# A change to a kernel

A Trainium2 kernel in raw Bass. Each change is traced through the code before it is run; then its result is given, and at the end why.

## The inputs

The reference program's inputs, by name, type and shape:

~~~text
x: float32 [1024, 128]
src: int32 [32768]
dst: int32 [32768]
edge_attr_64: float32 [32768, 64]
L0_gnn_mW1: float32 [320, 256]
L0_gnn_mb1: float32 [256]
L0_gnn_mW2: float32 [256, 256]
L0_gnn_mb2: float32 [256]
L0_gnn_mW3: float32 [256, 128]
L0_gnn_mb3: float32 [128]
L0_gnn_uW1: float32 [384, 256]
L0_gnn_ub1: float32 [256]
L0_gnn_uW2: float32 [256, 256]
L0_gnn_ub2: float32 [256]
L0_gnn_uW3: float32 [256, 128]
L0_gnn_ub3: float32 [128]
L1_gnn_W: float32 [128, 128]
L1_gnn_b: float32 [128]
~~~

## The kernel

This version passes the check below. Parts that the changes do not touch are left out, as marked.

~~~python
from contextlib import ExitStack
import concourse.bass as bass
from concourse import mybir
P = 128
ALU = mybir.AluOpType
ACT = mybir.ActivationFunctionType
F32 = mybir.dt.float32
F32R = mybir.dt.float32r
BF16 = mybir.dt.bfloat16
F16 = mybir.dt.float16
# ... lines 11 to 17 stand in the diff
    ED = edge_attr_t.shape[0]
    H = mW2.shape[0]
    NC = N // P
    KH = H // P
    GT = 4
    GE = GT * P
    GROUPS = TILES // GT
    HB = 512
    NH = N // HB
    HC = NC // NH
    halves_by_m = [(n, m) for n in range(NH) for m in range(KH)]
    VT = 10
    NW = 32
    WD = N // NW
    WK = WD * NC
    KR, KN, KP = 3, 86, 88
    MORE = NW * -(-TILES // VT)
# ... lines 35 to 43 stand in the diff
        def sem(name):
            return ctx.enter_context(nc.semaphore(name))
        bank = [ctx.enter_context(nc.psum_tensor(f"bank{i}", [P, HB], F32)) for i in range(8)]
        acc_bank = bank[0:2]
        z1t_bank = bank[4:6]
        z2_bank = [bank[3], bank[6]]
        msg_bank = bank[7]
        tab_bank = [bank[2], bank[3], bank[0], bank[1]]
# ... lines 52 to 56 left out
        agg_bank = bank[0:4]
# ... lines 58 to 67 stand in the diff
        u1_sb = sb("u1_sb", [P, 3, H])
# ... lines 69 to 76 left out
        ident = sb("ident", [P, P])
# ... lines 78 to 93 stand in the diff
        low_f = sb("low_f", [P, TILES + PAD])
        key_f = sb("key_f", [P, TILES + PAD])
# ... lines 96 to 101 stand in the diff
        back_iota = sb("back_iota", [NW, TILES])
        node_0 = sb("node_0", [NW, 1])
        upto = sb("upto", [NW, NW])
        end_mm = sb("end_mm", [P, 2, 2])
# ... lines 106 to 115 left out
        ct_sb = sb("ct_sb", [P, NC, N])
# ... lines 117 to 121 left out
        deg_in = sb("deg_in", [P, NC])
# ... lines 123 to 128 stand in the diff
        m_hi = sb("m_hi", [P, 2, GT, D], F32R)
        m_lo = sb("m_lo", [P, 2, GT, D], F32R)
        inc = sb("inc", [P, GT, N], F32R)
# ... lines 132 to 134 left out
        w1_hi, w1_lo = inc[:, 1, 0:2 * H], inc[:, 1, 2 * H:4 * H]
# ... lines 136 to 143 stand in the diff
        tail_sb = oh_key[:, :, :, :, :].rearrange("p h t r n -> p (h t r n)").bitcast(F32)
        y_sb = tail_sb[:, 0:N].rearrange("p (c d) -> p c d", c=NC)
        o_sb = tail_sb[:, N:2 * N].rearrange("p (c d) -> p c d", c=NC)
        splits = [
# ... lines 148 to 153 stand in the diff
        ld_idx = sem("ld_idx")
        ld_w1 = sem("ld_w1")
        ld_w = sem("ld_w")
        consts_pool = sem("consts_pool")
# ... lines 158 to 166 left out
        w_lo_ready = sem("w_lo_ready")
        xb_ready = sem("xb_ready")
# ... lines 169 to 177 stand in the diff
        ends_turned = sem("ends_turned")
# ... lines 179 to 193 left out
        into_ready = sem("into_ready")
# ... lines 195 to 203 stand in the diff
        h1_lo_ready = sem("h1_lo_ready")
        z2_psum = sem("z2_psum")
# ... lines 206 to 209 left out
        dist_ready = sem("dist_ready")
        inc_ready = sem("inc_ready")
        scattered = sem("scattered")
# ... lines 213 to 230 left out
        out_ready = sem("out_ready")
# ... lines 232 to 238 stand in the diff
        LAST_W = 2 * (NW - 2) + 1
# ... lines 240 to 243 left out
        FIRST = -2
# ... lines 245 to 251 stand in the diff
        @block.sync
        def _(sp):
            sp.dma_start(x_sb[:, :, :], x.rearrange("(c p) d -> p c d", p=P)).then_inc(ld_x, 16)
# ... lines 255 to 262 stand in the diff
                (ub1_sb[:, :], ub1_cols),
# ... lines 264 to 274 left out
            for to, frm in loads:
                sp.dma_start(to, frm).then_inc(ld_w, 16)
            def load_edges(g, b):
# ... lines 278 to 293 stand in the diff
                sp.dma_start(out[rows, :].rearrange("(c p) d -> p c d", p=P),
                             o_sb[:, 2 * pair:2 * pair + 2, :]).then_inc(stored, 16)
            sp.wait_ge(stored, 16 * NC // 2)
        @block.gpsimd
        def _(pool):
            steps = [0]
            def step(ins):
                steps[0] += 1
                ins.then_inc(pool_step, 1)
                pool.wait_ge(pool_step, steps[0])
            nc.gpsimd.iota(iota_f[:, :], pattern=[[1, N]], base=0, channel_multiplier=0,
                           allow_small_or_imprecise_dtypes=True).then_inc(consts_pool, 1)
            nc.gpsimd.iota(minus_base[:, :], pattern=[[-WK, NW]], base=0, channel_multiplier=0,
                           allow_small_or_imprecise_dtypes=True).then_inc(consts_pool, 1)
# ... lines 308 to 313 stand in the diff
            nc.gpsimd.affine_select(out=upto[:, :], in_=upto[:, :], compare_op=ALU.is_ge, fill=0.0,
                                    base=0, pattern=[[1, NW]], channel_multiplier=-1).then_inc(consts_pool, 1)
            step(nc.gpsimd.memset(ident[:, :], 0.0))
            nc.gpsimd.affine_select(out=ident[:, :], in_=ident[:, :], compare_op=ALU.not_equal, fill=1.0,
# ... lines 318 to 358 stand in the diff
                    mm = nc.tensor.transpose(bank[4][:, half * P:(half + 1) * P], dst_f[:, half * P:(half + 1) * P], ident[:, :])
                mm.then_inc(ends_turned, 1)
            def spread_ends():
# ... lines 362 to 369 stand in the diff
            def turn_starts():
# ... lines 371 to 410 left out
            def update_of_node(k):
# ... lines 412 to 418 stand in the diff
                pairs = [x.rearrange("p (b a n) -> p b a n", a=2, n=PAIR_ATT)
# ... lines 420 to 424 left out
                for w, x in ((u_node_hi, 1), (u_node_lo, 1), (u_node_hi, 2)):
                    for a in range(2):
                        mm = nc.tensor.matmul(pairs[0][:, :, a, :], w[:, 1, part], pairs[x][:, :, 1 - a, :],
                                              start=False, stop=(w is u_node_hi and x == 2), skip_group_check=True)
# ... lines 429 to 449 stand in the diff
                wait(pe, h2_ready, 2 * g + m - 1)
                parts = [(w, a, k) for w, a in ((w2_hi, h1_hi), (w2_lo, h1_hi), (w2_hi, h1_lo)) for k in range(KH)]
                for n, (w, a, k) in enumerate(parts):
                    mm = nc.tensor.matmul(z2_bank[m][:, :], w[:, k, m * P:(m + 1) * P], a[:, b, k, :],
                                          start=(n == 0), stop=(n == len(parts) - 1))
                mm.then_inc(z2_psum, 1)
            def messages(g):
                pe.wait_ge(h2_ready, 2 * g + 2)
                wait(pe, m_lo_ready, g)
                for t in range(GT):
                    for k in range(KH):
                        mm = nc.tensor.matmul(msg_bank[:, t * D:(t + 1) * D], h2_sb[:, k, t * P:(t + 1) * P],
                                              w3_sb[:, k, :], start=(t == 0 and k == 0), stop=(k == KH - 1),
                                              skip_group_check=True)
                mm.then_inc(m_psum, 1)
            def scatter(g, b, t):
                if t == 0:
                    pe.wait_ge(m_lo_ready, g + 1)
                pe.wait_ge(inc_ready, GT * g + (t + 1))
                for part in (m_hi, m_lo):
                    for n in range(NH):
                        mm = nc.tensor.matmul(acc_bank[n][:, :], part[:, b, t, :], inc[:, t, n * HB:(n + 1) * HB],
                                              start=(is_first(g) and t == 0 and part is m_hi), stop=False,
                                              skip_group_check=True)
                mm.then_inc(scattered, 1)
# ... lines 475 to 504 left out
            def group(g, b, i):
                now, nxt, past = exists(g), exists(g + 1), exists(g - 1)
                if now:
                    second_layer(g, b, 0)
                    second_layer(g, b, 1)
                more = isinstance(g, int) and g == LAST_W + 1
                if more:
                    scatter(g - 1, 1 - b, 0)
# ... lines 513 to 523 stand in the diff
                    window(i + 1)
                if past:
                    scatter(g - 1, 1 - b, 1)
                    scatter(g - 1, 1 - b, 2)
                    scatter(g - 1, 1 - b, 3)
            turn_starts()
# ... lines 530 to 536 stand in the diff
                    pe.wait_ge(sum_ready[n], 1)
                nc.tensor.matmul(u1_bank[n][m][:, :], u1_sb[:, 1, m * P:(m + 1) * P], sum_t[:, n * HB:(n + 1) * HB],
                                 start=True, stop=True).then_inc(u1_psum, 1)
            def update_second(n, m):
                if m == 0:
                    pe.wait_ge(u1_ready, KH * (n + 1))
# ... lines 543 to 589 left out
        def _(act):
# ... lines 591 to 593 left out
            for whole, hi, lo in splits[0:W1_SPLITS]:
                nc.scalar.copy(hi, whole).then_inc(w_hi_ready, 1)
            for n in range(NH):
# ... lines 597 to 612 stand in the diff
                nc.scalar.activation(h1_hi[:, b, k, :], z1t_bank[k][:, :], ACT.Relu).then_inc(h1_hi_ready, 1)
            def relu_second(g, m):
# ... lines 615 to 624 stand in the diff
                nc.scalar.copy(m_hi[:, b, :, :].rearrange("p t d -> p (t d)"), msg_bank[:, :]).then_inc(m_hi_ready, 1)
            def group(g, b, i):
                now, nxt, past = exists(g), exists(g + 1), exists(g - 1)
                if now:
                    relu_second(g, 0)
                if past:
                    distance(g - 1, 2)
                if now:
                    relu_second(g, 1)
                if nxt:
                    relu_first(g + 1, 1 - b, 0)
                if past:
# ... lines 637 to 660 stand in the diff
                act.wait_ge(u1_added, k + 1)
                nc.scalar.activation(uh_sb[:, m, n * HB:(n + 1) * HB], uh_sb[:, m, n * HB:(n + 1) * HB],
                                     ACT.Relu).then_inc(u1_ready, 1)
# ... lines 664 to 678 left out
        def _(dve):
            steps = [0]
            def step(ins):
                steps[0] += 1
                ins.then_inc(dve_step, 1)
            def settle():
                dve.wait_ge(dve_step, steps[0])
            def row_stats(rows, chunks, ready):
# ... lines 687 to 693 left out
                nc.vector.tensor_scalar(root[:, 0, part], mv[:, part, 1], LN_EPS, None, ALU.add).then_inc(ready, 1)
            def normalise(rows, chunks, roots, final):
# ... lines 696 to 698 left out
                for c in chunks:
# ... lines 700 to 706 stand in the diff
# ... lines 707 to 709 left out
            for n in range(NH):
                part = slice(n * HB, (n + 1) * HB)
# ... lines 712 to 717 stand in the diff
# ... lines 718 to 727 left out
# ... lines 728 to 739 stand in the diff
                                               h1_hi[:, b, k, :].bitcast(F32), ALU.max,
                                               ALU.subtract).then_inc(h1_lo_ready, 1)
            def low_messages(g, b):
                dve.wait_ge(m_hi_ready, g + 1)
# ... lines 744 to 753 stand in the diff
                now, nxt, past = exists(g), exists(g + 1), exists(g - 1)
                makes = made_in(i) and not (isinstance(g, int) and g == FIRST)
                if makes:
                    tile0 = window_tile(i + 2)
# ... lines 758 to 765 stand in the diff
                    incidence(g - 1, 2)
                if nxt:
                    low_first(g + 1, 1 - b, 0)
                if past:
                    incidence(g - 1, 3)
                if makes:
# ... lines 772 to 777 stand in the diff
                    incidence(g, 0)
# ... lines 779 to 792 stand in the diff
                nc.vector.tensor_scalar(oh_low[:, slot, j, :], iota_h[:, 0:P], low_f[:, bass.ds(tile, 1)], None, ALU.is_equal)
# ... lines 794 to 837 left out
            def degrees():
# ... lines 839 to 843 left out
                step(nc.vector.tensor_tensor(cnt[:, :], deg_in[:, :], deg_out[:, :], ALU.add))
# ... lines 845 to 852 stand in the diff
            step(nc.vector.scalar_tensor_tensor(in_w[:, 0, :], last, node_0[:, :], in_w[:, 0, :], ALU.is_ge, ALU.mult))
# ... lines 854 to 878 left out
            def middles():
# ... lines 880 to 888 left out
# ... lines 889 to 894 stand in the diff
# ... lines 895 to 913 left out
            for half in range(2):
                part = slice(half * MORE // 2, (half + 1) * MORE // 2)
                nc.vector.tensor_copy(more_i[:, 0, part], bank[4 + half][0:1, 0:MORE // 2])
                rows = nc.vector.scalar_tensor_tensor(more_i[:, 1, part], iota_f[0:1, part], float(VT),
# ... lines 918 to 924 stand in the diff
                dve.wait_ge(u1_psum, k + 1)
                nc.vector.tensor_tensor(uh_sb[:, m, n * HB:(n + 1) * HB], u1_bank[n][m][:, :],
                                        uh_sb[:, m, n * HB:(n + 1) * HB], ALU.add).then_inc(u1_added, 1)
# ... lines 928 to 970 left out
def kernel(**inputs):
# ... lines 972 to 975 left out
    tiles = a["src"].shape[0] // P
    def columns(v, n):
        return np.ascontiguousarray(v.reshape(-1, n).T)
    def row(v):
        return np.ascontiguousarray(v.reshape(1, -1))
    L = "L0_gnn_"
    arrays = {
# ... lines 983 to 988 stand in the diff
# ... lines 989 to 1002 left out
~~~

## The check

Each version is built for the chip and then run in the instruction-level simulator with its race detector on. The run must end, and the outputs must be finite and agree with the reference within bounds. A version can fail by a data race, a semaphore race, a deadlock, NaN or inf, wrong values, a read of memory that it has not written, or a refusal by the build. The simulator fills memory that was never written with NaN and refuses most reads of bytes that still belong to an earlier tile.

## Change 1, to the kernel above

~~~diff
--- before.py
+++ after.py
@@ -11,7 +11,7 @@
 I32 = mybir.dt.int32
 AX_X = mybir.AxisListType.X
 LN_EPS = 1e-5
-def gnn_preln_kernel(nc, x, src_cols, dst_cols, edge_attr_t, mW1, mb1, mW2, mb2_cols, mW3, mb3,
+def gnn_preln_kernel(nc, x, src_cols, dst_cols, dst_row, edge_attr_t, mW1, mb1, mW2, mb2_cols, mW3, mb3,
                      uW1, ub1_cols, uW2, ub2_cols, uW3, ub3, gcn_W, gcn_b, out):
     N, D = x.shape
     TILES = src_cols.shape[1]
@@ -35,9 +35,14 @@
     PAD = 2 * VT
     HOT = 2
     PAIR_ATT = 32
+    NEAR = 32
+    MAIN = GROUPS - 1
+    RING = 4
+    WINS = 4
     assert D == P and 2 * ED == P and H == 2 * P and GROUPS % 2 == 0
     table_a = nc.dram_tensor("table_a", [N, H], F32).ap()
-    table_b = nc.dram_tensor("table_b", [N, H], F32).ap()
+    table_bh = nc.dram_tensor("table_bh", [N, H], F32).ap()
+    table_bl = nc.dram_tensor("table_bl", [N, H], F32).ap()
     with ExitStack() as ctx:
         def sb(name, shape, dt=F32):
             return ctx.enter_context(nc.sbuf_tensor(name, shape, dt))
@@ -58,10 +63,6 @@
         x_sb = sb("x_sb", [P, NC, D])
         ends_i = sb("ends_i", [P, 2, TILES], I32)
         src_i, dst_i = ends_i[:, 0, :], ends_i[:, 1, :]
-        w1_sb = sb("w1_sb", [P, 2, H])
-        w1e_sb = sb("w1e_sb", [P, H])
-        b1_all = sb("b1_all", [P, H])
-        w2_sb = sb("w2_sb", [P, KH, H])
         b2_sb = sb("b2_sb", [P, KH])
         w3_sb = sb("w3_sb", [P, KH, D])
         b3_all = sb("b3_all", [P, D])
@@ -78,16 +79,16 @@
         ones_col = sb("ones_col", [P, 1])
         w2_hi = sb("w2_hi", [P, KH, H], F32R)
         w2_lo = sb("w2_lo", [P, KH, H], F32R)
-        u_node = sb("u_node", [P, 2, H])
-        u_node_hi = sb("u_node_hi", [P, 2, H], F32R)
-        u_node_lo = sb("u_node_lo", [P, 2, H], F32R)
+        w1e_hi = sb("w1e_hi", [P, H], F32R)
+        near_w = sb("near_w", [P, WINS, H], F32R)
+        near_raw = sb("near_raw", [P, 2, H])
         stats = sb("stats", [P, NC, 6])
         mv = sb("mv", [P, NC, 2])
         root = sb("root", [P, 2, NC])
         inv_root = sb("inv_root", [P, 2, NC])
         rstd, dinv = inv_root[:, 0, :], inv_root[:, 1, :]
         h_sb = sb("h_sb", [P, NC, D])
-        tab_sb = sb("tab_sb", [P, NC, 2, H])
+        tab_all = sb("tab_all", [P, 2 * NC * H])
         uh_sb = sb("uh_sb", [P, KH, N])
         src_f = sb("src_f", [P, TILES])
         dst_f = sb("dst_f", [P, TILES])
@@ -96,6 +97,16 @@
         neg_mid = sb("neg_mid", [P, TILES])
         half_gap = sb("half_gap", [P, TILES])
         times = sb("times", [P, TILES])
+        rest = sb("rest", [P, TILES])
+        base_f = sb("base_f", [P, GROUPS])
+        near_f = sb("near_f", [P, GROUPS])
+        base_i = sb("base_i", [1, GROUPS], I32)
+        lane_i = sb("lane_i", [P, 1], I32)
+        lane_f = sb("lane_f", [P, 1])
+        far_g = sb("far_g", [1, 2, GROUPS])
+        far_t = sb("far_t", [1, TILES])
+        far_i = sb("far_i", [1, 1 + GROUPS], I32)
+        ends_v = sb("ends_v", [P, 2, GT], I32)
         part_i = sb("part_i", [P, 2, TILES], I32)
         part_f = sb("part_f", [P, TILES])
         minus_base = sb("minus_base", [P, NW])
@@ -123,6 +134,9 @@
         cnt = sb("cnt", [P, NC])
         cb3 = sb("cb3", [P, NC, D])
         e_raw = sb("e_raw", [P, 2, GE])
+        e_hl = sb("e_hl", [P, 2, GE], F32R)
+        dst_all = sb("dst_all", [P, 2, GE], I32)
+        near_hot = sb("near_hot", [P, 2, GE], F32R)
         h1_hi = sb("h1_hi", [P, 2, KH, GE], F32R)
         h1_lo = sb("h1_lo", [P, 2, KH, GE], F32R)
         h2_sb = sb("h2_sb", [P, KH, GE])
@@ -136,8 +150,17 @@
         iota_f = ct_sb[:, 0, :]
         xb_sb = x_sb
         h_t = cb3[:, :, :].rearrange("p c d -> p (c d)")
-        tab_all = tab_sb[:, :, :, :].rearrange("p c t n -> p (c t n)")
-        got = tab_all.rearrange("p (b t s n) -> p b t s n", b=2, t=GT, s=2)
+        tab_sb = tab_all[:, 0:NC * H].rearrange("p (c n) -> p c n", c=NC)
+        b_hi = h1_hi[:, :, :, :].rearrange("p b k n -> p (b k n)").rearrange("p (c n) -> p c n", c=NC)
+        b_lo = h1_lo[:, :, :, :].rearrange("p b k n -> p (b k n)").rearrange("p (c n) -> p c n", c=NC)
+        u_node_hi = inc[:, 0, 0:2 * H].rearrange("p (k n) -> p k n", k=2)
+        u_node_lo = inc[:, 0, 2 * H:4 * H].rearrange("p (k n) -> p k n", k=2)
+        w1_sb = ct_sb[:, 1, 0:2 * H].rearrange("p (k n) -> p k n", k=2)
+        w2_sb = ct_sb[:, 1, 2 * H:4 * H].rearrange("p (k n) -> p k n", k=2)
+        w1e_sb = ct_sb[:, 2, 0:H]
+        b1_all = ct_sb[:, 2, H:2 * H]
+        u_node = ct_sb[:, 2, 2 * H:4 * H].rearrange("p (k n) -> p k n", k=2)
+        got = tab_all[:, :].rearrange("p (b t n) -> p b t n", b=RING, t=GT)
         u_a = tab_all[:, 0:KH * N].rearrange("p (k n) -> p k n", k=KH)
         sum_t = tab_all[:, KH * N:KH * N + N]
         x1_sb = tab_all[:, KH * N + N:KH * N + 2 * N].rearrange("p (c d) -> p c d", c=NC)
@@ -148,6 +171,7 @@
             (w1_sb[:, :, :].rearrange("p k n -> p (k n)"), w1_hi, w1_lo),
             (u_node[:, :, :], u_node_hi[:, :, :], u_node_lo[:, :, :]),
             (w2_sb[:, :, :], w2_hi[:, :, :], w2_lo[:, :, :]),
+            (w1e_sb, w1e_hi[:, :], None),
         ]
         W1_SPLITS = 1
         ld_x = sem("ld_x")
@@ -169,9 +193,13 @@
         u_node_ready = sem("u_node_ready")
         tab_psum = sem("tab_psum")
         tab_a_ready = sem("tab_a_ready")
-        tab_b_ready = sem("tab_b_ready")
+        ld_b1 = sem("ld_b1")
+        b_hi_ready = sem("b_hi_ready")
+        b_lo_ready = sem("b_lo_ready")
         tab_a_stored = sem("tab_a_stored")
-        tab_b_stored = sem("tab_b_stored")
+        b_stored = sem("b_stored")
+        base_ready = sem("base_ready")
+        far_ready = sem("far_ready")
         uh_psum = sem("uh_psum")
         uh_ready = sem("uh_ready")
         ends_ready = sem("ends_ready")
@@ -195,9 +223,16 @@
         into_psum = sem("into_psum")
         cb3_ready = sem("cb3_ready")
         sums_ready = sem("sums_ready")
-        ga_done = [[sem(f"ga_done{b}_{j}") for j in range(GT)] for b in range(2)]
-        gb_done = [[sem(f"gb_done{b}_{j}") for j in range(GT)] for b in range(2)]
-        pair_added = sem("pair_added")
+        ga_done = [[sem(f"ga_done{b}_{j}") for j in range(GT)] for b in range(RING)]
+        near_loaded = [sem("near_loaded0"), sem("near_loaded1")]
+        near_ready = sem("near_ready")
+        dst_loaded = [sem("dst_loaded0"), sem("dst_loaded1")]
+        e_cast = sem("e_cast")
+        e_ready = sem("e_ready")
+        far_idx = sem("far_idx")
+        far_got = sem("far_got")
+        far_half = sem("far_half")
+        far_added = sem("far_added")
         e_loaded = [sem("e_loaded0"), sem("e_loaded1")]
         z1t_psum = sem("z1t_psum")
         h1_hi_ready = sem("h1_hi_ready")
@@ -232,7 +267,7 @@
         stored = sem("stored")
         block = ctx.enter_context(nc.Block())
         def exists(g):
-            return not isinstance(g, int) or 0 <= g < GROUPS
+            return 0 <= g < MAIN
         def wait(engine, semaphore, value):
             if not isinstance(value, int) or value > 0:
                 engine.wait_ge(semaphore, value)
@@ -245,7 +280,7 @@
         def is_first(g):
             return isinstance(g, int) and g == 0
         def run_groups(engine, group, start, after=None):
-            for g in range(start, GROUPS + 1):
+            for g in range(start, MAIN + 1):
                 group(g, g % 2, g // 2)
                 if after and g in after:
                     after[g]()
@@ -255,8 +290,8 @@
             sp.dma_start(dst_i, dst_cols).then_inc(ld_idx, 16)
             sp.dma_start(src_i, src_cols).then_inc(ld_idx, 16)
             sp.dma_start(w1_sb[:, :, :], mW1[0:2 * D, :].rearrange("(k p) n -> p k n", p=P)).then_inc(ld_w1, 16)
+            sp.dma_start(b1_all, mb1.partition_broadcast(P)).then_inc(ld_b1, 16)
             loads = [
-                (b1_all[:, :], mb1.partition_broadcast(P)),
                 (w1e_sb[0:ED, :], mW1[2 * D:2 * D + ED, :]),
                 (w1e_sb[ED:P, :], mW1[2 * D:2 * D + ED, :]),
                 (u1_sb[:, :, :], uW1.rearrange("(k p) n -> p k n", p=P)),
@@ -278,16 +313,39 @@
                 cols = edge_attr_t[:, bass.ds(g * GE, GE)]
                 sp.dma_start(e_raw[0:ED, b, :], cols).then_inc(e_loaded[b], 16)
                 sp.dma_start(e_raw[ED:P, b, :], cols).then_inc(e_loaded[b], 16)
-            load_edges(0, 0)
-            load_edges(1, 1)
+            def load_targets(g, b):
+                sp.dma_start(dst_all[ED:P, b, :], dst_row[:, g * GE:(g + 1) * GE].partition_broadcast(P - ED)).then_inc(dst_loaded[b], 16)
+            def load_near(g):
+                wait(sp, near_ready, g - 1)
+                base = sp.value_load(base_i[0:1, g:g + 1], min_val=0, max_val=N - NEAR)
+                for half, table in enumerate((table_bh, table_bl)):
+                    rows = slice(ED + half * NEAR, ED + (half + 1) * NEAR)
+                    sp.dma_start(near_raw[rows, g % 2, :], table[bass.ds(base, NEAR), :]).then_inc(near_loaded[g % 2], 16)
+            for g in range(2):
+                load_edges(g, g)
+                load_targets(g, g)
             sp.wait_ge(tab_a_ready, NC // 2)
-            sp.dma_start(table_a.rearrange("(c p) n -> p c n", p=P), tab_sb[:, :, 0, :]).then_inc(tab_a_stored, 16)
-            sp.wait_ge(tab_b_ready, NC // 2)
-            sp.dma_start(table_b.rearrange("(c p) n -> p c n", p=P), tab_sb[:, :, 1, :]).then_inc(tab_b_stored, 16)
-            for i in range(GROUPS // 2 - 1):
-                for b in range(2):
-                    sp.wait_ge(z1t_psum, KH * (2 * i + b) + KH)
-                    load_edges(2 * i + b + 2, b)
+            sp.dma_start(table_a.rearrange("(c p) n -> p c n", p=P), tab_sb).then_inc(tab_a_stored, 16)
+            for pair in range(NC // 2):
+                rows = slice(2 * pair * P, 2 * (pair + 1) * P)
+                for ready, part, table in ((b_hi_ready, b_hi, table_bh), (b_lo_ready, b_lo, table_bl)):
+                    sp.wait_ge(ready, pair + 1)
+                    sp.dma_start(table[rows, :].rearrange("(c p) n -> p c n", p=P),
+                                 part[:, 2 * pair:2 * pair + 2, :].bitcast(F32)).then_inc(b_stored, 16)
+            sp.wait_ge(base_ready, 1)
+            sp.wait_ge(b_stored, 16 * NC)
+            sp.wait_ge(w_lo_ready, len(splits))
+            for g in range(MAIN):
+                load_near(g)
+                if g + 2 < MAIN:
+                    sp.wait_ge(e_ready, g + 1)
+                    load_edges(g + 2, g % 2)
+                    load_targets(g + 2, g % 2)
+            sp.wait_ge(far_ready, 1)
+            visits = sp.value_load(far_i[0:1, 0:1], min_val=1, max_val=GROUPS)
+            with sp.Fori(0, visits) as v:
+                sp.wait_ge(e_ready, v + MAIN)
+                load_edges(sp.value_load(far_i[0:1, bass.ds(v + 1, 1)], min_val=0, max_val=GROUPS - 1), 1)
             for pair in range(NC // 2):
                 sp.wait_ge(out_ready, pair + 1)
                 rows = slice(2 * pair * P, 2 * (pair + 1) * P)
@@ -308,6 +366,8 @@
             nc.gpsimd.iota(node_0[:, :], pattern=[[0, 1]], base=0, channel_multiplier=WD,
                            allow_small_or_imprecise_dtypes=True).then_inc(consts_pool, 1)
             nc.gpsimd.memset(ones_col[:, :], 1.0).then_inc(consts_pool, 1)
+            nc.gpsimd.iota(lane_i[:, :], pattern=[[0, 1]], base=0, channel_multiplier=1,
+                           allow_small_or_imprecise_dtypes=True).then_inc(consts_pool, 1)
             nc.gpsimd.iota(back_iota[:, :], pattern=[[-1, TILES]], base=TILES, channel_multiplier=0,
                            allow_small_or_imprecise_dtypes=True).then_inc(consts_pool, 1)
             step(nc.gpsimd.memset(upto[:, :], 1.0))
@@ -318,41 +378,47 @@
                                     base=0, pattern=[[-1, P]], channel_multiplier=1).then_inc(consts_pool, 1)
             for k, (whole, hi, lo) in enumerate(splits):
                 if k == W1_SPLITS:
-                    pool.wait_ge(ld_w, 16 * 15)
+                    pool.wait_ge(ld_w, 16 * 14)
                     nc.gpsimd.tensor_tensor(u_node[:, 0, :], u1_sb[:, 0, :], u1_sb[:, 2, :],
                                             ALU.add).then_inc(u_node_ready, 1)
                 pool.wait_ge(w_hi_ready, k + 1)
-                nc.gpsimd.tensor_tensor(lo, whole, hi.bitcast(F32), ALU.subtract).then_inc(w_lo_ready, 1)
+                if lo is not None:
+                    nc.gpsimd.tensor_tensor(lo, whole, hi.bitcast(F32), ALU.subtract).then_inc(w_lo_ready, 1)
+            nc.gpsimd.tensor_tensor(near_raw[:, :, :], w1e_sb.unsqueeze(1).broadcast_to([P, 2, H]),
+                                    w1e_hi[:, :].bitcast(F32).unsqueeze(1).broadcast_to([P, 2, H]),
+                                    ALU.subtract).then_inc(w_lo_ready, 1)
             pool.wait_ge(ld_idx, 32)
             pool.wait_ge(tab_a_stored, 16)
-            def gather_a(g, t):
-                b, tile = g % 2, g * GT + t
-                nc.gpsimd.indirect_dma_start(
-                    got[:, b, t, 0, :], None, table_a,
-                    bass.IndirectOffsetOnAxis(ap=ends_i[:, 0, tile:tile + 1], axis=0),
-                ).then_inc(ga_done[b][t], 16)
-            def gather_b(g, t):
-                b, tile = g % 2, g * GT + t
-                nc.gpsimd.indirect_dma_start(
-                    got[:, b, t, 1, :], None, table_b,
-                    bass.IndirectOffsetOnAxis(ap=ends_i[:, 1, tile:tile + 1], axis=0),
-                ).then_inc(gb_done[b][t], 16)
-            for t in range(GT):
-                gather_a(0, t)
-            pool.wait_ge(tab_b_stored, 16)
-            for t in range(GT):
-                gather_b(0, t)
-            for g in range(1, GROUPS):
-                if g >= 2:
-                    pool.wait_ge(z1t_psum, KH * (g - 1))
+            def gather_rows(to, table, ends, done):
+                nc.gpsimd.indirect_dma_start(to, None, table, bass.IndirectOffsetOnAxis(ap=ends, axis=0)).then_inc(done, 16)
+            for g in range(MAIN):
+                b = g % RING
+                if g >= RING:
+                    pool.wait_ge(z1t_psum, KH * (g - RING + 1))
                 for t in range(GT):
-                    gather_a(g, t)
-                    gather_b(g, t)
+                    tile = g * GT + t
+                    gather_rows(got[:, b, t, :], table_a, ends_i[:, 0, tile:tile + 1], ga_done[b][t])
+                pool.wait_ge(near_loaded[g % 2], 32 * (g // 2 + 1))
+                nc.gpsimd.tensor_copy(near_w[:, g % WINS, :], near_raw[:, g % 2, :]).then_inc(near_ready, 1)
+            pool.wait_ge(near_ready, MAIN)
+            pool.wait_ge(far_ready, 1)
+            visits = pool.value_load(far_i[0:1, 0:1], min_val=1, max_val=GROUPS)
+            with pool.Fori(0, visits) as v:
+                pool.wait_ge(z1t_psum, v * KH + KH * MAIN)
+                at = pool.value_load(far_i[0:1, bass.ds(v + 1, 1)], min_val=0, max_val=GROUPS - 1)
+                nc.gpsimd.tensor_copy(ends_v[:, :, :], ends_i[:, :, bass.ds(at * GT, GT)]).then_inc(far_idx, 1)
+                pool.wait_ge(b_stored, 16 * NC)
+                pool.wait_ge(far_idx, v + 1)
+                for t in range(GT):
+                    gather_rows(got[:, 3, t, :], table_a, ends_v[:, 0, t:t + 1], far_got)
+                    gather_rows(got[:, 0, t, :], table_bh, ends_v[:, 1, t:t + 1], far_got)
+                    gather_rows(got[:, 1, t, :], table_bl, ends_v[:, 1, t:t + 1], far_got)
+                pool.wait_ge(far_got, v * (16 * 3 * GT) + 16 * 3 * GT)
             nc.gpsimd.tensor_tensor(xb_sb[:, :, :], x_sb[:, :, :],
                                     ub3_all[:, :].unsqueeze(1).broadcast_to([P, NC, D]), ALU.add).then_inc(xb_ready, 1)
         @block.tensor
         def _(pe):
-            pe.wait_ge(consts_pool, 7)
+            pe.wait_ge(consts_pool, 8)
             def turn_ends():
                 pe.wait_ge(ends_ready, 1)
                 for half in range(2):
@@ -362,8 +428,8 @@
                 pe.wait_ge(end_mm_ready, 1)
                 for which in range(2):
                     for half in range(2):
-                        col = end_mm[:, half, which:which + 1].broadcast_to([P, NW])
-                        mm = nc.tensor.matmul(bank[5][0:NW, (2 * which + half) * P:(2 * which + half + 1) * P], col,
+                        col = end_mm[:, half, which:which + 1].broadcast_to([P, P])
+                        mm = nc.tensor.matmul(bank[5][:, (2 * which + half) * P:(2 * which + half + 1) * P], col,
                                               ident[:, :], start=(which == 0 and half == 0), stop=True,
                                               skip_group_check=True)
                 mm.then_inc(end_mm_psum, 1)
@@ -412,7 +478,7 @@
                 m, n = k // NH, k % NH
                 if k == 0:
                     pe.wait_ge(w_lo_ready, len(splits))
-                    pe.wait_ge(tab_b_ready, NC // 2)
+                    pe.wait_ge(b_lo_ready, NC // 2)
                 if k >= 2:
                     pe.wait_ge(uh_ready, k - 1)
                 to = bank[k % 2][:, :]
@@ -429,21 +495,47 @@
                 mm.then_inc(uh_psum, 1)
             for k in range(KH * NH):
                 update_of_node(k)
-            def first_layer(g, b, n, k):
-                part = slice(k * P, (k + 1) * P)
+            def edge_part(b, slot):
+                for k in range(KH):
+                    nc.tensor.matmul(z1t_bank[k][:, :], w1e_hi[:, k * P:(k + 1) * P], e_hl[:, b, :], start=True, stop=False,
+                                     skip_group_check=True)
+                for first in range(KH):
+                    k = first
+                    nc.tensor.matmul(z1t_bank[k][:, :], near_w[0:ED, slot or 0, k * P:(k + 1) * P], e_hl[0:ED, b, :],
+                                     start=False, stop=False, skip_group_check=True)
+                    if slot is not None:
+                        k = 1 - first
+                        nc.tensor.matmul(z1t_bank[k][:, :], near_w[ED:P, slot, k * P:(k + 1) * P], near_hot[ED:P, b, :],
+                                         start=False, stop=False, skip_group_check=True)
+            def turn_rows(b, t, k):
+                return nc.tensor.matmul(z1t_bank[k][:, t * P:(t + 1) * P], got[:, b, t, k * P:(k + 1) * P], ident[:, :],
+                                        start=False, stop=True, is_transpose=True, skip_group_check=True)
+            def first_layer(g, k):
                 if k == 0:
-                    pe.wait_ge(e_loaded[b], 32 * (n + 1))
+                    pe.wait_ge(e_ready, g + 1)
+                    pe.wait_ge(near_ready, g + 1)
                     wait(pe, h1_lo_ready, 2 * g)
-                    for h in range(KH):
-                        rows = slice(h * ED, (h + 1) * ED)
-                        nc.tensor.matmul(z1t_bank[h][:, :], w1e_sb[rows, h * P:(h + 1) * P], e_raw[rows, b, :],
-                                         start=True, stop=False, skip_group_check=True)
+                    edge_part(g % 2, g % WINS)
                 for t in range(GT):
-                    if k == 0 and t % 2 == 0:
-                        pe.wait_ge(pair_added, 2 * g + (t // 2 + 1))
-                    mm = nc.tensor.matmul(z1t_bank[k][:, t * P:(t + 1) * P], got[:, b, t, 0, part], ident[:, :],
-                                          start=False, stop=True, is_transpose=True, skip_group_check=True)
+                    if k == 0:
+                        pe.wait_ge(ga_done[g % RING][t], 16 * (g // RING + 1))
+                    mm = turn_rows(g % RING, t, k)
                 mm.then_inc(z1t_psum, 1)
+            def far_group(v):
+                g = v + MAIN
+                pe.wait_ge(e_ready, g + 1)
+                pe.wait_ge(h1_lo_ready, 2 * g)
+                edge_part(1, None)
+                pe.wait_ge(far_added, v + 1)
+                for k in range(KH):
+                    for t in range(GT):
+                        mm = turn_rows(3, t, k)
+                    mm.then_inc(z1t_psum, 1)
+                second_layer(g, 1, 0)
+                second_layer(g, 1, 1)
+                messages(g)
+                for t in range(GT):
+                    scatter(g, 1, t)
             def second_layer(g, b, m):
                 if m == 0:
                     pe.wait_ge(h1_lo_ready, 2 * g + 2)
@@ -513,11 +605,11 @@
                     messages(g)
                     more_windows()
                 if nxt:
-                    first_layer(g + 1, 1 - b, i + b, 0)
+                    first_layer(g + 1, 0)
                 if past and not more:
                     scatter(g - 1, 1 - b, 0)
                 if nxt:
-                    first_layer(g + 1, 1 - b, i + b, 1)
+                    first_layer(g + 1, 1)
                 if now and not more:
                     messages(g)
                 if b == 1 and summed_in(i):
@@ -530,7 +622,11 @@
             list_more()
             pe.wait_ge(uh_ready, KH * NH)
             pe.wait_ge(rows_ready, 2)
-            run_groups(pe, group, FIRST + 1, {LAST_W + 1: count_ends})
+            run_groups(pe, group, FIRST, {LAST_W + 1: count_ends})
+            pe.wait_ge(far_ready, 1)
+            visits = pe.value_load(far_i[0:1, 0:1], min_val=1, max_val=GROUPS)
+            with pe.Fori(0, visits) as v:
+                far_group(v)
             add_bias_of_sums()
             for n, m in halves_by_m:
                 if m == 0:
@@ -597,16 +693,18 @@
                 act.wait_ge(ht_psum, n + 1)
                 nc.scalar.activation(h_hi[:, n * HB:(n + 1) * HB], bank[n][:, :], ACT.Relu).then_inc(h_hi_ready, 1)
             for pair in range(NC // 2):
-                act.wait_ge(tab_psum, pair + 1)
-                nc.scalar.copy(tab_sb[:, 2 * pair:2 * pair + 2, 0, :],
-                               tab_bank[pair][:, :].rearrange("p (c n) -> p c n", c=2)).then_inc(tab_a_ready, 1)
-            act.wait_ge(ld_w, 16 * 15)
+                act.wait_ge(tab_psum, NC // 2 + pair + 1)
+                nc.scalar.copy(b_hi[:, 2 * pair:2 * pair + 2, :],
+                               tab_bank[pair][:, :].rearrange("p (c n) -> p c n", c=2)).then_inc(b_hi_ready, 1)
+            act.wait_ge(ld_w, 16 * 14)
             nc.scalar.activation(u_node[:, 1, :], u1_sb[:, 2, :], ACT.Copy, scale=-1.0).then_inc(u_node_ready, 1)
             for k, (whole, hi, lo) in enumerate(splits):
                 if k >= W1_SPLITS:
                     if k == W1_SPLITS:
                         act.wait_ge(u_node_ready, 2)
                     nc.scalar.copy(hi, whole).then_inc(w_hi_ready, 1)
+            def split_edges(b):
+                nc.scalar.copy(e_hl[:, b, :], e_raw[:, b, :]).then_inc(e_cast, 1)
             def relu_first(g, b, k):
                 act.wait_ge(z1t_psum, KH * g + k + 1)
                 wait(act, z2_psum, 2 * g - 2)
@@ -615,10 +713,11 @@
                 act.wait_ge(z2_psum, 2 * g + m + 1)
                 wait(act, m_psum, g)
                 nc.scalar.activation(h2_sb[:, m, :], z2_bank[m][:, :], ACT.Relu, bias=b2_sb[:, m:m + 1]).then_inc(h2_ready, 1)
-            def distance(g, t):
+            def distance(g, t, tile=None):
                 wait(act, inc_ready, GT * g + (t - 3))
+                tile = g * GT + t if tile is None else tile
                 nc.scalar.activation(dist[:, t, :], iota_h[:, :], ACT.Abs,
-                                     bias=neg_mid[:, bass.ds(g * GT + t, 1)]).then_inc(dist_ready, 1)
+                                     bias=neg_mid[:, bass.ds(tile, 1)]).then_inc(dist_ready, 1)
             def high_messages(g, b):
                 act.wait_ge(m_psum, g + 1)
                 wait(act, scattered, GT * (g - 1))
@@ -637,24 +736,47 @@
                     distance(g - 1, 3)
                 if nxt:
                     relu_first(g + 1, 1 - b, 1)
+                if exists(g + 2):
+                    act.wait_ge(e_loaded[b], 32 * (i + 2))
+                    wait(act, z1t_psum, KH * (g + 1))
+                    split_edges(b)
                 if now:
                     distance(g, 0)
                     high_messages(g, b)
                     distance(g, 1)
                 if b == 1 and summed_in(i):
                     window_out(i + 1)
+            def far_group(v):
+                g = v + MAIN
+                act.wait_ge(e_loaded[1], v * 32 + 32 * (MAIN // 2 + 1))
+                act.wait_ge(z1t_psum, KH * g)
+                split_edges(1)
+                at = act.value_load(far_i[0:1, bass.ds(v + 1, 1)], min_val=0, max_val=GROUPS - 1)
+                for t in range(GT):
+                    distance(g, t, at * GT + t)
+                act.wait_ge(z2_psum, KH * g)
+                for k in range(KH):
+                    act.wait_ge(z1t_psum, KH * g + (k + 1))
+                    nc.scalar.activation(h1_hi[:, 1, k, :], z1t_bank[k][:, :], ACT.Relu).then_inc(h1_hi_ready, 1)
+                relu_second(g, 0)
+                relu_second(g, 1)
+                act.wait_ge(scattered, GT * g)
+                high_messages(g, 1)
             def window_out(w):
                 act.wait_ge(w_psum, w + 1)
                 nc.scalar.copy(ct_sb[:, :, bass.ds(w * WD, WD)],
                                bank[2][:, 0:WK].rearrange("p (d a) -> p a d", a=NC)).then_inc(w_out, 1)
-            group(FIRST, FIRST % 2, FIRST // 2)
             for k in range(KH * NH):
                 m, n = k // NH, k % NH
                 act.wait_ge(uh_psum, k + 1)
                 nc.scalar.activation(uh_sb[:, m, n * HB:(n + 1) * HB], bank[k % 2][:, :], ACT.Identity,
                                      bias=ub1_sb[:, m:m + 1]).then_inc(uh_ready, 1)
             act.wait_ge(mids_ready, 1)
-            run_groups(act, group, FIRST + 1)
+            run_groups(act, group, FIRST)
+            act.wait_ge(far_ready, 1)
+            visits = act.value_load(far_i[0:1, 0:1], min_val=1, max_val=GROUPS)
+            with act.Fori(0, visits) as v:
+                far_group(v)
             act.wait_ge(sums_ready, 1)
             nc.scalar.copy(sum_t[:, 0:HB], acc_bank[0][:, :]).then_inc(sum_ready[0], 1)
             for k, (n, m) in enumerate(halves_by_m):
@@ -700,7 +822,7 @@
                     hh = nc.vector.tensor_scalar(h_sb[:, c, :], rows[:, c, :], mv[:, c, 0:1], rstd[:, c:c + 1],
                                                  ALU.subtract, ALU.mult)
                 hh.then_inc(final, 1)
-            dve.wait_ge(consts_pool, 7)
+            dve.wait_ge(consts_pool, 8)
             step(nc.vector.tensor_copy(iota_h[:, :], iota_f[:, :]))
             dve.wait_ge(ld_x, 16)
             row_stats(x_sb, range(NC), var_ready)
@@ -712,6 +834,12 @@
                 dve.wait_ge(h_hi_ready, n + 1)
                 nc.vector.scalar_tensor_tensor(h_lo[:, part], bank[n][:, :], 0.0, h_hi[:, part].bitcast(F32),
                                                ALU.max, ALU.subtract).then_inc(h_lo_ready, 1)
+            dve.wait_ge(ld_b1, 16)
+            for pair in range(NC // 2):
+                dve.wait_ge(tab_psum, pair + 1)
+                nc.vector.tensor_tensor(tab_sb[:, 2 * pair:2 * pair + 2, :],
+                                        tab_bank[pair][:, :].rearrange("p (c n) -> p c n", c=2),
+                                        b1_all.unsqueeze(1).broadcast_to([P, 2, H]), ALU.add).then_inc(tab_a_ready, 1)
             dve.wait_ge(ld_idx, 32)
             nc.vector.tensor_copy(dst_f[:, :], dst_i).then_inc(ends_ready, 1)
             step(nc.vector.tensor_copy(src_f[:, :], src_i))
@@ -728,12 +856,11 @@
             turned = bank[4][:, 0:2 * P].rearrange("p (h e) -> p h e", h=2)
             step(nc.vector.tensor_reduce(end_mm[:, :, 0], turned, AX_X, ALU.min))
             nc.vector.tensor_reduce(end_mm[:, :, 1], turned, AX_X, ALU.max).then_inc(end_mm_ready, 1)
-            dve.wait_ge(ld_w, 16 * 15)
             for pair in range(NC // 2):
-                dve.wait_ge(tab_psum, NC // 2 + pair + 1)
-                nc.vector.tensor_tensor(tab_sb[:, 2 * pair:2 * pair + 2, 1, :],
+                dve.wait_ge(b_hi_ready, pair + 1)
+                nc.vector.tensor_tensor(b_lo[:, 2 * pair:2 * pair + 2, :],
                                         tab_bank[pair][:, :].rearrange("p (c n) -> p c n", c=2),
-                                        b1_all[:, :].unsqueeze(1).broadcast_to([P, 2, H]), ALU.add).then_inc(tab_b_ready, 1)
+                                        b_hi[:, 2 * pair:2 * pair + 2, :].bitcast(F32), ALU.subtract).then_inc(b_lo_ready, 1)
             def low_first(g, b, k):
                 dve.wait_ge(h1_hi_ready, KH * g + k + 1)
                 nc.vector.scalar_tensor_tensor(h1_lo[:, b, k, :], z1t_bank[k][:, :], 0.0,
@@ -744,10 +871,10 @@
                 nc.vector.tensor_tensor(m_lo[:, b, :, :].rearrange("p t d -> p (t d)"), msg_bank[:, :],
                                         m_hi[:, b, :, :].rearrange("p t d -> p (t d)").bitcast(F32),
                                         ALU.subtract).then_inc(m_lo_ready, 1)
-            def incidence(g, t):
+            def incidence(g, t, tile=None, times=times):
                 dve.wait_ge(dist_ready, GT * g + (t + 1))
                 wait(dve, scattered, GT * g + (t - 3))
-                tile = bass.ds(g * GT + t, 1)
+                tile = bass.ds(g * GT + t if tile is None else tile, 1)
                 nc.vector.tensor_scalar(inc[:, t, :], dist[:, t, :], half_gap[:, tile], times[:, tile],
                                         ALU.is_equal, ALU.mult).then_inc(inc_ready, 1)
             def group(g, b, i):
@@ -758,8 +885,8 @@
                     one_hots(i + 2, tile0, b, (0, 1))
                 if past:
                     incidence(g - 1, 1)
-                if nxt:
-                    add_pairs(g + 1, 1 - b, i + b)
+                if exists(g + 2):
+                    near_one_hot(g + 2, b, i + 1)
                 if makes:
                     one_hots(i + 2, tile0, b, (2,))
                 if past:
@@ -772,6 +899,8 @@
                     one_hots(i + 2, tile0, b, (3,))
                 if nxt:
                     low_first(g + 1, 1 - b, 1)
+                if exists(g + 2):
+                    low_edges(g + 2, b)
                 if makes:
                     one_hots(i + 2, tile0, b, (4,))
                 if now:
@@ -779,14 +908,27 @@
                     low_messages(g, b)
                 if b == 1 and summed_in(i):
                     window_sums(i + 1)
-            def add_pairs(g, b, n):
-                for half in range(2):
-                    tiles = slice(2 * half, 2 * half + 2)
-                    for t in (2 * half, 2 * half + 1):
-                        dve.wait_ge(ga_done[b][t], 16 * (n + 1))
-                        dve.wait_ge(gb_done[b][t], 16 * (n + 1))
-                    nc.vector.tensor_tensor(got[:, b, tiles, 0, :], got[:, b, tiles, 0, :], got[:, b, tiles, 1, :],
-                                            ALU.add).then_inc(pair_added, 1)
+            def near_one_hot(g, b, n):
+                dve.wait_ge(dst_loaded[b], 16 * (n + 1))
+                wait(dve, z1t_psum, KH * (g - 1))
+                nc.vector.tensor_scalar(near_hot[ED:P, b, :], dst_all[ED:P, b, :], near_f[ED:P, g:g + 1], None, ALU.is_equal)
+            def low_edges(g, b):
+                dve.wait_ge(e_cast, g + 1)
+                nc.vector.tensor_tensor(e_hl[ED:P, b, :], e_raw[ED:P, b, :], e_hl[ED:P, b, :].bitcast(F32),
+                                        ALU.subtract).then_inc(e_ready, 1)
+            def far_group(v):
+                g = v + MAIN
+                low_edges(g, 1)
+                at = dve.value_load(far_i[0:1, bass.ds(v + 1, 1)], min_val=0, max_val=GROUPS - 1)
+                for t in range(GT):
+                    incidence(g, t, at * GT + t, rest)
+                dve.wait_ge(far_got, v * (16 * 3 * GT) + 16 * 3 * GT)
+                nc.vector.tensor_tensor(got[:, 3, :, :], got[:, 3, :, :], got[:, 0, :, :], ALU.add).then_inc(far_half, 1)
+                dve.wait_ge(far_half, v + 1)
+                nc.vector.tensor_tensor(got[:, 3, :, :], got[:, 3, :, :], got[:, 1, :, :], ALU.add).then_inc(far_added, 1)
+                low_first(g, 1, 0)
+                low_first(g, 1, 1)
+                low_messages(g, 1)
             def window_tile(w):
                 return dve.value_load(rows_i[0:1, bass.ds(w, 1)], min_val=0, max_val=TILES - 1)
             def one_hot(slot, j, tile, base):
@@ -845,8 +987,35 @@
                 settle()
                 nc.vector.tensor_tensor(cb3[:, :, :], b3_all[:, :].unsqueeze(1).broadcast_to([P, NC, D]),
                                         cnt[:, :].unsqueeze(2).broadcast_to([P, NC, D]), ALU.mult).then_inc(cb3_ready, 1)
-            group(FIRST, FIRST % 2, FIRST // 2)
             dve.wait_ge(end_mm_psum, 1)
+            step(nc.vector.tensor_copy(lane_f[:, :], lane_i[:, :]))
+            step(nc.vector.tensor_reduce(base_f[:, :], bank[5][:, 0:TILES].rearrange("p (g t) -> p g t", t=GT), AX_X, ALU.min))
+            settle()
+            step(nc.vector.tensor_scalar(lane_f[ED + NEAR:P, :], lane_f[ED + NEAR:P, :], -float(NEAR), None, ALU.add))
+            step(nc.vector.tensor_scalar(base_f[:, :], base_f[:, :], float(N - NEAR), None, ALU.min))
+            settle()
+            nc.vector.tensor_copy(base_i[:, :], base_f[0:1, :]).then_inc(base_ready, 1)
+            step(nc.vector.tensor_scalar(near_f[:, :], base_f[:, :], lane_f[:, :], -float(ED), ALU.add, ALU.add))
+            step(nc.vector.tensor_tensor(far_t[:, :].rearrange("p (g t) -> p g t", t=GT),
+                                         bank[5][0:1, TILES:2 * TILES].rearrange("p (g t) -> p g t", t=GT),
+                                         base_f[0:1, :].unsqueeze(2).broadcast_to([1, GROUPS, GT]), ALU.subtract))
+            settle()
+            step(nc.vector.tensor_reduce(far_g[:, 0, :], far_t[:, :].rearrange("p (g t) -> p g t", t=GT), AX_X, ALU.max))
+            step(nc.vector.tensor_scalar(far_g[:, 1, :], iota_f[0:1, 0:GROUPS], -1.0, float(GROUPS), ALU.mult, ALU.add))
+            settle()
+            step(nc.vector.memset(far_g[:, 0, GROUPS - 1:GROUPS], float(N)))
+            settle()
+            step(nc.vector.scalar_tensor_tensor(far_g[:, 1, :], far_g[:, 0, :], float(NEAR) - 0.5, far_g[:, 1, :],
+                                                ALU.is_gt, ALU.mult))
+            settle()
+            step(nc.vector.tensor_reduce(far_t[:, 0:1], far_g[:, 1, :], AX_X, ALU.max))
+            settle()
+            step(nc.vector.tensor_copy(far_i[:, 0:1], far_t[:, 0:1]))
+            step(nc.vector.tensor_scalar(far_t[:, 1:2], far_t[:, 0:1], -1.0, float(GROUPS), ALU.mult, ALU.add))
+            settle()
+            nc.vector.tensor_scalar(far_i[:, 1:1 + GROUPS], iota_f[0:1, 0:GROUPS], far_t[:, 1:2], float(GROUPS - 1),
+                                    ALU.add, ALU.min).then_inc(far_ready, 1)
+            settle()
             first, last = bank[5][0:NW, 0:TILES], bank[5][0:NW, TILES:2 * TILES]
             step(nc.vector.tensor_scalar(in_w[:, 0, :], first, node_0[:, :], float(WD - 1), ALU.subtract, ALU.is_le))
             settle()
@@ -889,6 +1058,18 @@
                 settle()
                 nc.vector.tensor_tensor(half_gap[:, :], half_gap[:, :], part_f[:, :], ALU.max).then_inc(mids_ready, 1)
                 dve.wait_ge(mids_ready, 1)
+                by_group = part_f[:, :].rearrange("p (g t) -> p g t", t=GT)
+                step(nc.vector.tensor_tensor(by_group, dst_f[:, :].rearrange("p (g t) -> p g t", t=GT),
+                                             base_f[:, :].unsqueeze(2).broadcast_to([P, GROUPS, GT]), ALU.subtract))
+                settle()
+                step(nc.vector.tensor_scalar(rest[:, :], part_f[:, :], float(NEAR) - 0.5, None, ALU.is_gt))
+                settle()
+                step(nc.vector.memset(rest[:, MAIN * GT:TILES], 1.0))
+                settle()
+                step(nc.vector.tensor_tensor(rest[:, :], rest[:, :], times[:, :], ALU.mult))
+                settle()
+                step(nc.vector.tensor_tensor(times[:, :], times[:, :], rest[:, :], ALU.subtract))
+                settle()
             middles()
             dve.wait_ge(lo_psum, 1)
             nc.vector.tensor_copy(rows_i[:, :], bank[4][0:1, P:P + NW + 1]).then_inc(rows_ready, 1)
@@ -918,7 +1099,10 @@
                                                       bank[6 + half][0:1, 0:MORE // 2], ALU.mult, ALU.add)
             rows.then_inc(rows_ready, 1)
             dve.wait_ge(rows_ready, 2)
-            run_groups(dve, group, FIRST + 1, {LAST_W: more_windows, LAST_W + 1: degrees})
+            run_groups(dve, group, FIRST, {LAST_W: more_windows, LAST_W + 1: degrees})
+            visits = dve.value_load(far_i[0:1, 0:1], min_val=1, max_val=GROUPS)
+            with dve.Fori(0, visits) as v:
+                far_group(v)
             dve.wait_ge(sums_ready, 2)
             nc.vector.tensor_copy(sum_t[:, HB:N], acc_bank[1][:, :]).then_inc(sum_ready[1], 1)
             for k, (n, m) in enumerate(halves_by_m):
@@ -983,6 +1167,7 @@
         "x": a["x"],
         "src_cols": columns(a["src"], P),
         "dst_cols": columns(a["dst"], P),
+        "dst_row": row(a["dst"]),
         "edge_attr_t": np.ascontiguousarray(a["edge_attr_64"].T),
         "mW1": a[L + "mW1"], "mb1": row(a[L + "mb1"]),
         "mW2": a[L + "mW2"], "mb2_cols": columns(a[L + "mb2"], P),
~~~

### Trace

1. The diff in order.
   - Signature and constants: adds `dst_row`, NEAR 32, MAIN = GROUPS-1, RING 4, WINS 4. `table_b` becomes `table_bh` and `table_bl`.
   - Buffers: the weight staging tiles become slices of `ct_sb`, and `u_node_hi/lo` become slices of `inc`. `b_hi/b_lo` are views of `h1_hi/h1_lo`. `got` has four slots of `tab_all`. `near_w`, `near_raw`, `e_hl`, `dst_all`, `near_hot` and small tiles are new.
   - `splits` grows to 4. Semaphores are added for near, edge and far work.
   - SP: `ld_b1`, stores of table B parts, `load_near`, targets, a far loop.
   - Pool: one more iota, w1e low part, ring gathers, near copies, a far loop.
   - PE: `spread_ends` over 128 partitions, `edge_part`, `far_group`.
   - ACT: `b_hi`, `split_edges`, a far loop.
   - DVE: table A, `b_lo`, `near_one_hot`, `low_edges`, far list, `rest`, a far loop.
   - Host: passes `dst_row`.

2. Constants. The b1 load leaves `loads`, so 15 DMAs become 14; Pool and ACT both wait `16 * 14`. DVE waits `ld_b1` 16 for the moved one. The added `lane_i` iota raises `consts_pool` to 8, and PE and DVE wait 8. `w_lo_ready`: three subtracts with a `lo`, plus the `near_raw` subtract, give 4 = `len(splits)`. `w_hi_ready` reaches 4 on ACT, and Pool waits `k + 1` = 4 before reading `w1e_hi`. All agree.

3. Tables. DVE waits `tab_psum >= pair+1`, adds b1 and increments `tab_a_ready`. ACT waits `NC // 2 + pair + 1` and writes `b_hi`; DVE waits `b_hi_ready` before subtracting from the same bank, so the two readers of the bank are ordered. SP stores NC parts, each on its own ready count, and `b_stored` ends at 16*NC. Could DVE's table A, now ahead of `ends_ready`, block PE in `turn_ends`? That needs PE to call it before the table matmuls; the call is in lines left out, so nothing printed shows a cycle.

4. Aliases of `h1_hi/h1_lo`. Does `relu_first(0)` overwrite `b_hi` before its store has read it? ACT needs `z1t_psum` 1, PE needs `near_ready` 1, Pool needs `near_loaded[0]` 32, and SP issues that load after `sp.wait_ge(b_stored, 16 * NC)`. Closed.

5. Aliases in `ct_sb` and `inc`. w1 and w2 fill row 1, and w1e, b1 and `u_node` fill row 2, ending at 4H = 1024 columns. `window_out` overwrites them; it follows PE work after `update_of_node`, whose `k == 0` waits `w_lo_ready` 4, the last Pool read. ACT's and DVE's own reads come earlier. `inc[:, 0]` is first overwritten by `incidence(0, 0)`, which needs `dist_ready` 1. ACT reaches that after `relu_first(0)`, behind PE's `first_layer(0)`, which follows all `update_of_node` matmuls. Which other names share `inc` stands partly in lines left out.

6. Ring of `got`. One slot is 4*256 columns, four slots 4096 = 2*NC*H at N = 1024. Slots 0 and 1 cover `tab_sb`; Pool waits `tab_a_stored` first. At g = 4 slot 0 is reused after `z1t_psum >= KH*1`, when group 0 is transposed. PE waits `ga_done[g % 4][t] >= 16*(g//4+1)`; each semaphore has one DMA in flight. Clean, and the Trainium skill's DMA page asks for one semaphore per in-flight slot.

7. `near_raw` and `near_w`. `load_near(2)` waits `near_ready >= 1`, so copy 0 has read buffer 0. Rows 0..63 keep the low w1e part, 64..95 get bh and 96..127 bl. Copy 4 into slot 0 follows `z1t_psum >= KH`, so group 0's matmuls have read it. `near_loaded[0]` is 32 at g = 0, 64 at g = 2. SP waits `w_lo_ready` before overwriting Pool's rows 64..127. Closed.

8. Edge halves. At g = -2, b = 0, i = -1: ACT waits `e_loaded[0] >= 32` and splits. DVE waits `dst_loaded[0] >= 16`, builds `near_hot`, then `e_cast >= 1`, overwrites `e_hl[64:128]` with the low part and raises `e_ready` to 1. PE waits `e_ready >= g+1`. At g = 0, group 2 reuses b = 0: ACT and DVE wait `z1t_psum >= KH`, and SP loads only after `e_ready >= 1`. That `dst_all` load follows the earlier DVE read, since `e_ready` is raised by a later instruction of the FIFO Vector queue. Closed.

9. Does this cycle? ACT in group g waits for edges g+2. SP issues them in trip g, after `near_ready >= g-1` and `e_ready >= g+1`; DVE raised the latter in group g-2. PE's `first_layer(g+1)` needs `e_ready` g+2, raised in DVE group g-1. Every demand looks backward. The last trip, g = MAIN, has only `past` work. No cycle.

10. `edge_part`. After the two full-height `w1e_hi` matmuls, operands sit at partitions 0 or 64 with K = 64, in F32R on both sides. The order is low rows to bank 4, high rows to bank 5, low rows to bank 5, high rows to bank 4. Could the second and third collide? The Trainium skill's PSUM page says different row tiles may not write one bank at once. The third shares a row group with the first, which began before the second, so any overlap is a small tail. This cannot be excluded on silicon; no two engines are involved, and the PE queue keeps the order of the adds. It stays a weak doubt. `start=True` occurs once per bank and all later writes accumulate.

11. Far list. Column g of `far_g[:, 1]` is GROUPS-g if the span exceeds 31.5, else 0. The last group is forced to N, so visits >= 1. `far_i[1+j]` is min(j+GROUPS-visits, GROUPS-1). Each dependent DVE pair has a `settle()` between. `rest` marks edges beyond the window and all of the last group, and `times` loses them, so each edge counts once. `near_f` gives base..base+31 on both 32-lane blocks.

12. DVE never waits `far_ready`, yet loads `far_i`. Is that a race? Entry 0 is written by a `step` and settled. Entry v+1 is loaded after `low_edges`, which waits `e_cast >= MAIN+v+1`; only ACT's far loop, behind `act.wait_ge(far_ready, 1)`, raises that. Ordered.

13. Far counts, GROUPS even. b = 1 had MAIN//2 main groups, so visit 0 needs `e_loaded[1]` = 32*(MAIN//2+1). `far_got` gains 192 per visit from 12 DMAs, is waited only at its full total, and Pool waits it before the next. `got[3]`, `got[0]` and `got[1]` are refilled after `z1t_psum >= KH*(MAIN+v)`, and the second add waits `far_half`. `m_hi[1]` is rewritten after `scattered >= GT*g`. ACT issues all `distance` calls before the relus, and DVE's `incidence` matches. No stall.

14. Space. Removed tiles free 12 KiB, additions take about 23 KiB; the total cannot be formed with lines left out.

15. Weighing. No certain fault follows from the printed lines. The residual doubts are the row-tile neighbours in step 10, the unseen `turn_ends` call and unseen aliases of `inc`. The riskiest new access is DVE's load of `far_i`, closed by `dve.wait_ge(e_cast, g + 1)`. The forecast is a pass.

Verdict before the run: it passes the check (chance of passing: 71 in 100).

### Result

The version failed with a data race.

~~~text
PsumBankConflict: PSUM bank conflict (core 0): PE WRITE(bank5) and the earlier PE WRITE(bank5) both use PSUM bank 5, partitions 0-31, and nothing orders them: the earlier instruction is PE instruction #109 and engine PE is only synchronized with PE instructions through #105. PSUM collision: two Tensor Engine matmuls from different row tiles (stationary operands at SBUF partitions 64 and 0, tiling mode 64x128) write the same PSUM bank quadrant (partitions 0-127 and 0-127) without ordering. The PE array runs different row tiles of one tiling mode concurrently; on trn2 this is NRT error 1004 (PSUM_COLLISION) at 4 or more fp32 columns per matmul and silently wrong sums at 1-2 columns.
Prior Instruction I-2588 :  PE Matmult out=[dt.float32@bank5_set:[[512, 128], [1, 512]]] in=[dt.float32r@near_hot_set+65536:[[1024, 64], [1, 512]], dt.float32r@near_w_set+65664:[[1024, 64], [1, 128]]] start_tensor_calc=False stop_tensor_calc=False tile_size=(64, 128) tile_position=(64, 0) 
Current Instruction I-2589 :  PE Matmult out=[dt.float32@bank5_set:[[512, 128], [1, 512]]] in=[dt.float32r@e_hl_set:[[1024, 64], [1, 512]], dt.float32r@near_w_set+128:[[1024, 64], [1, 128]]] start_tensor_calc=False stop_tensor_calc=False tile_size=(64, 128) tile_position=(0, 0) 
~~~

## Trying a fix

Step 10 found it: I-2588 and I-2589, its second and third matmuls, put row tiles 64 and 0 into bank5 unordered. Copying the high edge half into the unused `near_hot` rows 0-63 allows one 128-row matmul per bank; `far_group` keeps only row tile 0.

~~~diff
--- before.py
+++ after.py
@@ -500,11 +500,10 @@
                     nc.tensor.matmul(z1t_bank[k][:, :], w1e_hi[:, k * P:(k + 1) * P], e_hl[:, b, :], start=True, stop=False,
                                      skip_group_check=True)
-                for first in range(KH):
-                    k = first
-                    nc.tensor.matmul(z1t_bank[k][:, :], near_w[0:ED, slot or 0, k * P:(k + 1) * P], e_hl[0:ED, b, :],
-                                     start=False, stop=False, skip_group_check=True)
-                    if slot is not None:
-                        k = 1 - first
-                        nc.tensor.matmul(z1t_bank[k][:, :], near_w[ED:P, slot, k * P:(k + 1) * P], near_hot[ED:P, b, :],
+                for k in range(KH):
+                    if slot is None:
+                        nc.tensor.matmul(z1t_bank[k][:, :], near_w[0:ED, 0, k * P:(k + 1) * P], e_hl[0:ED, b, :],
+                                         start=False, stop=False, skip_group_check=True)
+                    else:
+                        nc.tensor.matmul(z1t_bank[k][:, :], near_w[:, slot, k * P:(k + 1) * P], near_hot[:, b, :],
                                          start=False, stop=False, skip_group_check=True)
             def turn_rows(b, t, k):
@@ -705,4 +704,5 @@
                     nc.scalar.copy(hi, whole).then_inc(w_hi_ready, 1)
             def split_edges(b):
+                nc.scalar.copy(near_hot[0:ED, b, :], e_raw[0:ED, b, :])
                 nc.scalar.copy(e_hl[:, b, :], e_raw[:, b, :]).then_inc(e_cast, 1)
             def relu_first(g, b, k):
~~~

Main groups then use no row tiles, and far groups use only row tile 0. The new ACT copy precedes the one that raises `e_cast`, so `e_ready` covers it; the `z1t_psum` wait protects the earlier reads. DVE writes only rows 64-127. No count or allocation changes. The sums keep every product. The main risk is a later fault in the loops or aliases that this first stop hid. Chance of passing: 77 in 100.

The patched version passed the check.

The pass confirms that the reported conflict is gone and shows no later fault in the simulator; the patched version was not run on a chip. The patch cures the fault: no wait is added, and each main-group product stays in the sum. It costs an extra ACT copy per group. In far groups nothing reads that copy, so `split_edges(1)` could leave it out.

## Why change 1 failed

The deciding rule is in the Trainium skill's PSUM page: different row tiles of one tiling mode may not write one bank quadrant at once, and software must order them. Before the change `w1e_sb[rows, ...]` gave each bank a single row tile, so queue order was enough.

A chip would likely be harmed: the skill page measured error 1004 from 4 columns up, and here there are 512. How much these two overlap on silicon was not measured.

The trace in hindsight. Step 10 found the exact pair and cited the rule, then set it aside: "any overlap is a small tail. This cannot be excluded on silicon; no two engines are involved, and the PE queue keeps the order of the adds." It let queue order, or a short overlap, weigh as nearly sufficient. The page it cited says the opposite for row tiles and asks for synchronization. `edge_part` has no semaphore wait between the calls, so the pair was unordered on every schedule.

It missed that the last call, high rows to bank 4, is likewise unordered against the first call's low rows there; the patched version has neither pair, since one full-height matmul per bank replaces both calls. Step 15 ranked all this as a residual doubt; its "No certain fault follows from the printed lines" is false, since the unordered pair stands in the printed `edge_part`.

Step 14's "about 23 KiB" holds: `w1e_hi`, `near_w`, `near_raw`, `e_hl`, `dst_all` and `near_hot` make 1 + 4 + 2 + 4 + 4 + 4 = 19 KiB per partition, and the small tiles add about 3.5 KiB with TILES = 2 * P, which the two P-wide halves in `turn_ends` and the bank 5 slices imply. The build did go through.

To carry over. When matmuls from different row tiles of one tiling mode (here stationary operands at partitions 0 and 64) write the same PSUM bank quadrant, accumulating or not, look for a completion wait between them; PE program order does not close it. Without a wait or an explicit drain between them, they can be made one matmul, as here, or write different banks.
